# A change to a kernel

A Trainium2 kernel in raw Bass. Each change is traced through the code before it is run; then its result is given, and at the end why.

## The inputs

From the reference program:

~~~python
kernel_name = 'mk_macaron_d1_jaxref_r8_261d13'
~~~

The reference program's inputs, by name, type and shape:

~~~text
L0_attn_resid: float32 [4, 1024, 128]
L0_attn_W_Q: float32 [128, 16, 64]
L0_attn_W_K: float32 [128, 16, 64]
L0_attn_W_V: float32 [128, 16, 64]
L0_attn_W_out: float32 [64, 16, 128]
L0_attn_b_out: float32 [128]
L0_ffn_wqkv: float32 [2, 128, 1536]
L0_ffn_q_scale: float32 [2, 64]
L0_ffn_k_scale: float32 [2, 64]
L0_ffn_wo: float32 [2, 512, 128]
L0_ffn_ln_g: float32 [2, 128]
L0_ffn_ln_b: float32 [2, 128]
L0_ffn_w1: float32 [2, 128, 682]
L0_ffn_b1: float32 [2, 682]
L0_ffn_w2: float32 [2, 341, 128]
L0_ffn_b2: float32 [2, 128]
~~~

## The kernel

This version passes the check below. Parts that the changes do not touch are left out, as marked.

~~~python
from contextlib import ExitStack
import concourse.bass as bass
from concourse import mybir
F32 = mybir.dt.float32
BF16 = mybir.dt.bfloat16
F32R = mybir.dt.float32r
ACT = mybir.ActivationFunctionType
ALU = mybir.AluOpType
AX = mybir.AxisListType
P = 128
BANK = 512
GROUP = BANK // P
# ... lines 13 to 15 left out
def build_program(nc, x_in, wq_t, wk_t, wv, w_out, b_out, wqkv, qk_scale, wo, ln_g, ln_b,
                  w1, b1, w2, b2, rot_cos, rot_sin, local_mask, not_first, causal_mask, identity,
                  out):
    B, TOKENS, DIM = x_in.shape
    T = TOKENS // P
    DEPTH, _, INNER3 = wqkv.shape
    INNER = INNER3 // 3
    DH = qk_scale.shape[3]
    HEADS = INNER // DH
    PAIRS = HEADS // 2
    HID = w2.shape[1]
    HC = (HID + P - 1) // P
    HROWS = [min(P, HID - P * j) for j in range(HC)]
    NT = DEPTH * T
    W = P // 2
    AH = wq_t.shape[1]
    ADH = wq_t.shape[0]
    APAIRS = AH // 2
    CAUSAL_SCALE = float(ADH) ** -0.5
    assert DIM == P and DH == W and ADH == W and B * P == BANK and INNER == BANK
    with ExitStack() as ctx:
        def sb(name, shape, dt=F32, at=ctx):
            return at.enter_context(nc.sbuf_tensor(name, shape, dt))
# ... lines 39 to 41 left out
        ident = sb("ident", [P, P])
# ... lines 43 to 75 left out
        xn = sb("xn", [P, T, P])
        local = ExitStack()
        y = sb("y", [P, B, NT, P], at=local)
        h_hi = sb("h_hi", [P, 2, B, P + 4], F32R, at=local)
# ... lines 80 to 87 left out
        v_cur = sb("v_cur", [P, B, INNER], at=local)
# ... lines 89 to 104 left out
        xn_parts = sb("xn_parts", [P, 2, T * P], F32R, at=causal)
        m_sb = sb("m_sb", [P, 2, APAIRS, 2, P], F32R, at=causal)
        wv_hi = sb("wv_hi", [P, AH * ADH], F32R, at=causal)
        wv_lo = sb("wv_lo", [P, AH * ADH], F32R, at=causal)
        wout_sb = sb("wout_sb", [P, APAIRS, P], at=causal)
        ca_p = sb("ca_p", [P, 2, 2, T * P], at=causal)
# ... lines 111 to 125 left out
        ps_v = bank("ps_v")
        ps_t = bank("ps_t")
        ps_s = bank("ps_s", 2)
        ps_w = bank("ps_w")
# ... lines 130 to 137 left out
        names = """
            ln_stats ln_aggr ln_veps ln_rstd ln_out
            wqkv_hi wqkv_ready w1_hi w1_ready b1_folded b1_ready
            zeroed row_zeroed turned_in h_hi h_ready
            qk_made squared rot_cos rot_sin rotated summed clamped powered scaled
            q_turned k_turned q_ready k_ready s_made max_ready exp_done inverted
            p_lo_turned p_hi_turned pt_lo pt_hi v_made v_ready z_made z_normed z_turned z_ready
            o_made y1_ready
# ... lines 146 to 152 stand in the diff
        v_own = [sem(f"v_own{b}") for b in range(B)]
        v_prev = [sem(f"v_prev{b}") for b in range(B)]
        def wait(eng, s, n):
            if not isinstance(n, int) or n > 0:
                eng.wait_ge(s, n)
# ... lines 158 to 161 left out
        NU = NT * B
# ... lines 163 to 171 left out
        def unit(v):
            return 0 <= v < NU
        def tile(m):
            return 0 <= m < NT
        def pe_stack(pe, p):
            U, N = NU * p, NT * p
            def turn_in(i):
                if i < T:
                    pe.wait_ge(S["ln_out"], T * p + i + 1)
                else:
                    pe.wait_ge(S["y2_done"], N + i - T + 1)
                for b in range(B):
                    mm = pe.transpose(ps_w[:, P * b:P * b + P], y[:, b, i, :], ident[:])
                mm.then_inc(S["turned_in"], 1)
            def fold_bias():
                pe.wait_ge(const_loaded, CONSTS)
                for lay in range(DEPTH):
                    for c_ in range(2):
                        for j in range(HC):
                            at = (2 * lay + c_) * HC + j
                            cols = slice(HID * c_ + P * j, HID * c_ + P * j + HROWS[j])
                            mm = pe.matmul(ps_t[0:HROWS[j], at:at + 1], raw_w1(lay)[:, cols],
                                           b_col[:, lay:lay + 1], start=True, stop=True)
                mm.then_inc(S["b1_folded"], 1)
            for s in range(-1, SLOTS):
                i, k = divmod(s, B)
                lay = min(i, NT - 1) // T
                def project(dst, c_, b):
                    cols = slice(INNER * c_, INNER * c_ + INNER)
                    for n, (part_h, part_w) in enumerate(PARTS):
                        mm = pe.matmul(dst, (h_hi, h_lo)[part_h][:, i % 2, b, 0:P],
                                       (wqkv_hi, wqkv_lo)[part_w][:, lay, cols],
                                       start=(n == 0), stop=(n == len(PARTS) - 1))
                    return mm
# ... lines 206 to 216 left out
                def project_v():
                    wait(pe, S["v_ready"], U + s)
                    project(ps_v[:, :], 2, k).then_inc(S["v_made"], 1)
# ... lines 220 to 239 left out
                def project_out(v):
                    pe.wait_ge(S["z_ready"], U + v + 1)
                    for j in range(PAIRS):
                        mm = pe.matmul(ps_z[:, 0:P], z_t[:, j, :], wo_sb[:, v // B // T, j, :],
                                       start=(j == 0), stop=(j == PAIRS - 1))
                    mm.then_inc(S["o_made"], 1)
# ... lines 246 to 278 left out
                def values(v):
                    m, b = v // B, v % B
                    wait(pe, S["y1_ready"], U + v)
                    pe.wait_ge(S["v_ready"], U + v + 1)
                    pe.wait_ge(v_own[b], 16 * (N + m + 1))
                    wait(pe, v_prev[b], 16 * ((NT - 1) * p + m))
                    pe.wait_ge(S["pt_lo"], U + v + 1)
                    pe.wait_ge(S["pt_hi"], U + v + 1)
                    for h in range(HEADS):
                        for w in range(2):
                            mm = pe.matmul(ps_z[W * w:W * w + W, DH * h:DH * h + DH],
                                           probs_t[:, slot(h), W * w:W * w + W],
                                           (v_mix, v_cur)[w][:, b, DH * h:DH * h + DH],
                                           start=True, stop=True, skip_group_check=True)
                    mm.then_inc(S["z_made"], 1)
# ... lines 294 to 311 left out
                def widen(m, j):
# ... lines 313 to 323 left out
                    for c_, dst in enumerate(wide_banks(j)):
                        cols = slice(HID * c_ + P * j, HID * c_ + P * j + HROWS[j])
                        for n, (part_h, part_w) in enumerate(PARTS):
                            mm = pe.matmul(dst[0:HROWS[j], :], (w1_hi, w1_lo)[part_w][:, m // T, cols],
# ... lines 328 to 377 left out
        def wide_banks(j):
            return ((ps_qk[:, 0:BANK], ps_qk[:, BANK:2 * BANK]), (ps_t, ps_w),
                    (ps_s[:, 0:BANK], ps_s[:, BANK:2 * BANK]))[j]
        def act_stack(act, p):
            U, N = NU * p, NT * p
            sc = nc.scalar
            def place_tile(i):
# ... lines 385 to 391 stand in the diff
                        e = sc.copy(part[W:P, par, :, 0], part[W:P, 1 - par, :, P])
                    else:
                        e = sc.activation(part[W:P, par, :, 0], src[W:P, :, 0], ACT.Copy, scale=0.0)
                e.then_inc(S["h_hi"], 1)
            def split_rest():
                act.wait_ge(const_loaded, CONSTS)
                for lay in range(1, DEPTH):
                    for c_ in range(3):
                        cols = slice(INNER * c_, INNER * c_ + INNER)
# ... lines 401 to 405 left out
            for s in range(-1, SLOTS):
                i, k = divmod(s, B)
                def square():
                    act.wait_ge(S["qk_made"], U + s + 1)
                    wait(act, S["summed"], U + s)
                    sc.activation(sq[:, :, :, :], ps_qk[:, :], ACT.Square).then_inc(S["squared"], 1)
# ... lines 412 to 417 left out
                def p_out(v):
                    act.wait_ge(S["p_lo_turned"], U + v + 1)
                    sc.copy(probs_t[:, 0:GROUP, :], ps_t[:, :]).then_inc(S["pt_lo"], 1)
                    act.wait_ge(S["p_hi_turned"], U + v + 1)
                    sc.copy(probs_t[:, GROUP:HEADS, :], ps_w[:, :]).then_inc(S["pt_hi"], 1)
                def exponentials(v, half):
                    if half == 0:
                        act.wait_ge(S["max_ready"], U + v + 1)
                        wait(act, S["inverted"], U + v - 1)
                    for h in range(GROUP * half, GROUP * half + GROUP):
                        e = sc.activation(probs[:, h, :], ps_s[:, P * h:P * h + P], ACT.Exp,
# ... lines 429 to 440 stand in the diff
                def gelu(m, j):
                    act.wait_ge(S["gv_made"], HC * (N + m) + j + 1)
                    if j == 0:
                        wait(act, S["w2_made"], N + m)
                    sc.activation(u_t[0:HROWS[j], j, :], wide_banks(j)[1][0:HROWS[j], :], ACT.Gelu,
                                  bias=b1_col[0:HROWS[j], m // T, 1, j:j + 1]).then_inc(S["gelu_done"], 1)
                def z_out(v):
                    act.wait_ge(S["z_turned"], U + v + 1)
                    sc.copy(z_t[:, :, :], ps_z[:, :].rearrange("p (j t) -> p j t", j=PAIRS))\
                      .then_inc(S["z_ready"], 1)
                def heads_out():
                    act.wait_ge(S["m_made"], AH - 3)
                    for g, done in enumerate(("m_hi", "m_hi", "ca_pt_act", "ca_exp")):
                        src = (ps_qk, ps_s)[g // 2][:, BANK * (g % 2):BANK * (g % 2) + BANK]
                        sc.copy(m_sb[:, g // 2, GROUP * (g % 2):GROUP * (g % 2) + GROUP, 0, :],
                                src.rearrange("p (h k) -> p h k", h=GROUP)).then_inc(S[done], 1)
# ... lines 457 to 466 stand in the diff
                    exponentials(s - 2, 0)
                if k == 1 and tile(i - 2):
                    hidden_out(i - 2)
                if k == 2 and tile(i + 1):
# ... lines 471 to 478 stand in the diff
                if wide:
                    sc.activation(warm[:, 0:1], eps_t[:, 0:1], ACT.Gelu)
                    gelu(i - 2, 0)
                    gelu(i - 2, 1)
                if unit(s - 3):
                    z_out(s - 3)
                if wide:
                    gelu(i - 2, 2)
                    sc.activation(warm[:, 1:2], eps_t[:, 0:1], ACT.Exp)
                if p == 0 and s == NU + 4:
                    heads_out()
# ... lines 490 to 497 stand in the diff
            v.tensor_copy(ident_bf[:, :], ident[:, :])
            v.tensor_copy(cmask[:, :, :], probs[:, 3:5, :])
            v.tensor_copy(half_ident[:, :, :], probs[:, 5:7, :])
            v.tensor_copy(lmask[:, :, :], probs[:, 0:3, :]).then_inc(masks_ready, 1)
            dve.wait_ge(masks_ready, 1)
        def scale_tables(dve, lay):
            v = nc.vector
            half, tiles = DH // 2, slice(lay * T, lay * T + T)
# ... lines 506 to 513 left out
        def split_wqkv(dve, lay):
            for c_ in range(3):
                cols = slice(INNER * c_, INNER * c_ + INNER)
                dve.wait_ge(S["wqkv_hi"], 3 * lay + c_ + 1)
                nc.vector.tensor_tensor(wqkv_lo[:, lay, cols], raw_wqkv(lay, c_),
                                        wqkv_hi[:, lay, cols], ALU.subtract).then_inc(S["wqkv_ready"], 1)
        def split_w1(dve):
# ... lines 521 to 526 left out
            for lay in range(DEPTH):
                dve.wait_ge(S["w1_hi"], lay + 1)
                v.scalar_tensor_tensor(w1_lo[:, lay, :], raw_w1(lay), g_col[:, lay:lay + 1],
                                       w1_hi[:, lay, :], ALU.mult, ALU.subtract).then_inc(S["w1_ready"], 1)
# ... lines 531 to 548 left out
        def pool_enter(pool, p, t):
# ... lines 550 to 558 left out
            for b in range(B):
                st = g.tensor_scalar(y[:, b, t, :], x[:, b, t, :], ln_mv[:, b, 0:1], ln_rs[:, b:b + 1],
                                     ALU.subtract, ALU.mult)
            st.then_inc(S["ln_out"], 1)
        def dve_stack(dve, p):
            v = nc.vector
            U, N = NU * p, NT * p
# ... lines 566 to 574 stand in the diff
                    dve.wait_ge(S["exp_done"], U + u + 1)
                    wait(dve, S["z_normed"], U + u)
                    v.reciprocal(rinv[:, :], rsum[:, u % 2, :]).then_inc(S["inverted"], 1)
                def q_out(u):
                    dve.wait_ge(S["q_turned"], U + u + 1)
                    v.tensor_copy(q_t[:, u % 2, :, :], ps_t[:, :].rearrange("p (j t) -> p j t", j=PAIRS))\
                     .then_inc(S["q_ready"], 1)
# ... lines 582 to 587 left out
                def rotate_sin():
                    wait(dve, S["rotated"], U + s)
                    half = DH // 2
                    src = ps_qk[:, :].rearrange("p (c h d) -> p c h d", c=2, h=HEADS)
# ... lines 592 to 609 left out
                def row_max(u):
                    dve.wait_ge(S["s_made"], U + u + 1)
                    wait(dve, S["exp_done"], U + u - 1)
                    v.tensor_reduce(nmax[:, u % 2, :], ps_s[:, :].rearrange("p (h c) -> p h c", h=HEADS),
                                    AX.X, ALU.max, negate=True).then_inc(S["max_ready"], 1)
                def norm_z(u):
                    dve.wait_ge(S["z_made"], U + u + 1)
# ... lines 617 to 622 left out
                def hidden_stats(m):
                    dve.wait_ge(S["h2_copied"], h2_count(p, m))
                    dve.wait_ge(S["row_zeroed"], DEPTH * p + m // T + 1)
                    wait(dve, S["hn_ready"], N + m)
                    for b in range(B):
                        st = v.bn_stats(stats[:, b, :], h2[:, b, :])
                    st.then_inc(S["c_stats"], 1)
                    dve.wait_ge(S["c_stats"], N + m + 1)
                    v.memset(spare[:, :], 0.0)
                    for b in range(B):
                        st = v.bn_aggr(mv[:, b, :], stats[:, b, :])
                    st.then_inc(S["c_agg"], 1)
# ... lines 635 to 638 left out
                def gate(m, j):
                    dve.wait_ge(S["gelu_done"], HC * (N + m) + j + 1)
# ... lines 641 to 644 left out
                def add_ffn(m):
                    dve.wait_ge(S["w2_made"], N + m + 1)
# ... lines 647 to 651 left out
                def finish_tile(m):
                    t = into(m)
                    dve.wait_ge(S["y2_done"], N + m + 1)
# ... lines 655 to 665 left out
                def heads_rest():
                    for g, (ready, n, done) in enumerate((("m_hi", 1, "ca_x_added"), ("m_hi", 2, "ca_pt_dve"),
                                                          ("ca_pt_act", 1, "m_lo"), ("ca_exp", 1, "ca_z_ready"))):
                        dve.wait_ge(S[ready], n)
                        src = (ps_qk, ps_s)[g // 2][:, BANK * (g % 2):BANK * (g % 2) + BANK]
                        pairs = slice(GROUP * (g % 2), GROUP * (g % 2) + GROUP)
                        v.tensor_tensor(m_sb[:, g // 2, pairs, 1, :], src.rearrange("p (h k) -> p h k", h=GROUP),
                                        m_sb[:, g // 2, pairs, 0, :], ALU.subtract).then_inc(S[done], 1)
# ... lines 674 to 677 left out
                        scale_tables(dve, 0)
                    continue
                if unit(s - 3):
# ... lines 681 to 696 stand in the diff
                    hidden_rest(i - 2)
                if k == 2 and tile(i + 1):
                    place_rest(i + 1)
                if unit(s):
# ... lines 701 to 713 left out
                if p == 0 and s == NU + 5:
                    dve.wait_ge(S["wv_hi"], 1)
                    v.tensor_tensor(wv_lo[:, :], wv_raw, wv_hi[:, :], ALU.subtract).then_inc(S["wv_lo"], 1)
# ... lines 717 to 729 left out
        def pool_stack(pool, p):
            g = nc.gpsimd
            U, N = NU * p, NT * p
            for s in range(SLOTS):
# ... lines 734 to 759 left out
                def enter_causal(t):
# ... lines 761 to 768 left out
                    if t == T - 1:
                        st.then_inc(S["ca_xn"], 1)
# ... lines 771 to 783 left out
                if k == 2 and tile(i - 1) and (i - 1) % T == 0:
                    if p == 0:
                        pool.wait_ge(S["wqkv_ready"], 3 * DEPTH)
                    wait(pool, S["hn_ready"], N + i - 1)
                    pool.wait_ge(S["scaled"], U + s + 1)
                    g.memset(h2[0:1, :, W:P], 0.0).then_inc(S["row_zeroed"], 1)
                    pool.wait_ge(S["row_zeroed"], DEPTH * p + (i - 1) // T + 1)
        HALF = T // 2
        UNITS = 2 * T
# ... lines 793 to 797 left out
        def score_bank(i):
            return BANK * (i % 2) if i < HALF else 0
        def part_scale(g):
            return CAUSAL_SCALE if g < 2 else 1.0
        def start_bank(g):
            return (ps_s[:, 0:BANK], ps_s[:, BANK:2 * BANK], ps_v, ps_t, ps_w, ps_z,
# ... lines 804 to 827 stand in the diff
                    pe.wait_ge(S["ca_exp"], 1 + UNITS * n + 2 * (i - 1))
                elif tail:
                    pe.wait_ge(S["ca_exp"], 1 + UNITS * n)
# ... lines 831 to 840 left out
                for half in range(2):
                    for h in range(2):
                        r = slice(W * h, W * h + W)
                        mm = pe.matmul((ps_qk, ps_s)[h][:, at + P * i:at + P * i + P], half_ident[r, half, :],
                                       cmask[r, half, :], start=False, stop=(half == 1), skip_group_check=True)
                        if half:
                            mm.then_inc(S["ca_s"], 1)
            def turn(n, i, h):
                pe.wait_ge(S["ca_exp"], 1 + UNITS * n + 2 * i + h + 1)
                for g in range(groups(i)):
                    k = groups_before(i, h, g)
                    dst, read = ((ps_v, "ca_pt_dve"), (ps_t, "ca_pt_act"))[k % 2]
                    pe.wait_ge(S[read], 1 + EV * n + k // 2)
                    for kt in range(GROUP * g, min(i + 1, GROUP * g + GROUP)):
# ... lines 855 to 866 stand in the diff
                    for h in range(2):
                        mm = pe.matmul(ps_z[W * h:W * h + W, P * (i % HALF):P * (i % HALF) + P],
                                       va[:, pair // 2 % 2, kt, P * (pair % 2) + W * h:P * (pair % 2) + W * h + W], ca_pt[:, i % 2, h, kt, :],
                                       start=(kt == 0), stop=(kt == i), skip_group_check=True)
                mm.then_inc(S["ca_pv"], 1)
            def spread_inverses(n, half):
                pe.wait_ge(S["ca_rinv_ready"], 2 * n + half + 1)
                for i in range(HALF * half, HALF * half + HALF):
                    mm = pe.transpose(ps_w[:, P * (i % HALF):P * (i % HALF) + P],
                                      ca_rinv[:, i % HALF, :, :], ident[:])
                mm.then_inc(S["ca_r_made"], 1)
            def project_out(n, pair, half):
                pe.wait_ge(S["ca_z_ready"], 1 + 2 * n + half + 1)
                for i in range(HALF):
                    mm = pe.matmul(ps_w[:, P * i:P * i + P], ca_z[:, P * i:P * i + P],
                                   wout_sb[:, pair, :], start=True, stop=True)
                mm.then_inc(S["ca_o"], 1)
            def project(pair, g, dst=ps_w):
                for m, (part_m, part_x) in enumerate(PARTS):
                    mm = pe.matmul(dst[:, 0:BANK], m_sb[:, g // 2, pair, part_m, :],
                                   xn_parts[:, part_x, BANK * (g % 2):BANK * (g % 2) + BANK],
# ... lines 888 to 956 stand in the diff
                    pe.wait_ge(S["ca_x_added"], 1 + 2 * n)
                spread_inverses(n, 0)
# ... lines 959 to 993 stand in the diff
            def evacuate(n, i, h):
                for g in range(groups(i)):
                    k = groups_before(i, h, g)
                    if k % 2:
                        act.wait_ge(S["ca_pt"], 2 * EV * n + k + 1)
# ... lines 999 to 1030 stand in the diff
                exponential(n, par, 2, 0)
                exponential(n, par, 2, 1)
                if tail:
                    spread_out(n - 1, 1)
                evacuate(n, 1, 0)
                evacuate(n, 1, 1)
                exponential(n, par, 3, 0)
                exponential(n, par, 3, 1)
# ... lines 1039 to 1058 stand in the diff
            def q_rest(n, par, g, src=ps_w):
                dve.wait_ge(S["ca_q_hi"], 4 * n + g + 1)
                cols = slice(BANK * (g % 2), BANK * (g % 2) + BANK)
                v.scalar_tensor_tensor(qm[:, par, g // 2, 1, cols], src[:, 0:BANK], part_scale(g),
                                       qm[:, par, g // 2, 0, cols], ALU.mult, ALU.subtract)\
                 .then_inc(S["ca_q_ready"], 1)
            def evacuate(n, i, h):
                for g in range(groups(i)):
                    k = groups_before(i, h, g)
                    if k % 2 == 0:
                        dve.wait_ge(S["ca_pt"], 2 * EV * n + k + 1)
# ... lines 1070 to 1077 stand in the diff
                dve.wait_ge(S["ca_exp"], 1 + UNITS * n + UNITS // 2 * (half + 1))
                wait(dve, S["ca_r_made"], 1 + 2 * n + half)
                v.reciprocal(ca_inv[:, :, :], ca_rsum[:, par, HALF * half:HALF * half + HALF, :])\
                 .then_inc(S["ca_inverted"], 1)
                dve.wait_ge(S["ca_inverted"], 2 * n + half + 1)
                v.tensor_copy(ca_rinv[:, :, :, :], ca_inv[:, :, :].unsqueeze(3).broadcast_to([P, HALF, 2, W]))\
                 .then_inc(S["ca_rinv_ready"], 1)
            def z_out(n, half):
# ... lines 1086 to 1119 stand in the diff
                evacuate(n, 0, 0)
                evacuate(n, 0, 1)
                if tail:
                    z_out(n - 1, 1)
                row_max(n, par, 3, 0)
                row_max(n, par, 3, 1)
# ... lines 1126 to 1132 stand in the diff
                    q_rest(n + 1, 1 - par, 0)
                row_max(n, par, 4, 0)
                row_max(n, par, 4, 1)
                evacuate(n, 3, 0)
                evacuate(n, 3, 1)
                invert(n, par, 0)
# ... lines 1139 to 1146 stand in the diff
                    q_rest(n + 1, 1 - par, 2)
# ... lines 1148 to 1177 stand in the diff
                    st.then_inc(S["ca_xn"], 1)
                pool.wait_ge(S["ca_xn"], b + 1)
                g.tensor_tensor(x[:, b, :, :], x[:, b, :, :], bout_row[:, :].unsqueeze(1).broadcast_to([P, T, P]),
                                ALU.add).then_inc(S["ca_bias"], 1)
        tables = [(table[:, lay * T:lay * T + T, :, :], base.rearrange("(t p) c d -> p t c d", p=P))
                  for lay in range(DEPTH) for table, base in ((cos_t, rot_cos), (sin_t, rot_sin))]
        def load_rest(sp):
# ... lines 1185 to 1192 left out
            for dst, src in masks:
                sp.dma_start(dst, src).then_inc(mask_loaded, 16)
# ... lines 1195 to 1204 left out
            for dst, src in rest:
                sp.dma_start(dst, src).then_inc(const_loaded, 16)
        def sp_stack(sp, p):
            U, N = NU * p, NT * p
# ... lines 1209 to 1211 left out
            def load_heads():
                sp.wait_ge(S["z_made"], NU)
                for c_, src in enumerate((wq_t, wk_t)):
                    for r in range(2):
                        sp.dma_start(wqk_sb[W * r:W * r + W, c_, :, :],
                                     src.rearrange("k (j r) n -> k r j n", r=2)[:, r, :, :]).then_inc(wqk_loaded, 16)
# ... lines 1218 to 1341 left out
    pair = lambda a, b: np.concatenate([a, b], axis=1)
# ... lines 1343 to 1346 left out
    own, before = np.where(j <= i, 0.0, MASKED), np.where(j >= i, 0.0, MASKED)
# ... lines 1348 to 1385 left out
~~~

## The check

Each version is built for the chip and then run in the instruction-level simulator with its race detector on. The run must end, and the outputs must be finite and agree with the reference within bounds. A version can fail by a data race, a semaphore race, a deadlock, NaN or inf, wrong values, a read of memory that it has not written, or a refusal by the build. The simulator fills memory that was never written with NaN and refuses most reads of bytes that still belong to an earlier tile.

## Change 1, to the kernel above

~~~diff
--- before.py
+++ after.py
@@ -146,7 +146,7 @@
             h2_copied c_stats c_agg c_eps c_rstd hn_ready hn_turned hn_hi hn_ready_t
             gv_made gelu_done u_done w2_made y2_done
             m_made m_hi m_lo wv_hi wv_lo ca_stats ca_aggr ca_veps ca_rstd ca_xn ca_bias
-            ca_turned ca_xn_hi ca_xn_lo ca_proj ca_q_hi ca_q_ready ca_v_ready
+            ca_turned ca_xn_hi ca_xn_lo ca_proj ca_v_made ca_q_hi ca_q_ready ca_v_ready
             ca_s ca_max ca_exp ca_pt ca_pt_dve ca_pt_act ca_pv
             ca_inverted ca_rinv_ready ca_r_made ca_rt_ready ca_z_ready ca_o ca_x_added""".split()
         S = {n: sem(n) for n in names}
@@ -385,7 +385,7 @@
                 act.wait_ge(S["turned_in"], N + i + 1)
                 wait(act, S["h_ready"], N + i)
                 par, src = i % 2, ps_w[:, :].rearrange("p (b t) -> p b t", b=B)
-                sc.copy(h_hi[0:W, par, :, 0:P], src[0:W])
+                sc.copy(h_hi[0:W, par, :, 0:P], src[0:W]).then_inc(S["h_hi"], 1)
                 sc.copy(h_hi[W:P, par, :, 1:P + 1], src[W:P])
                 for part in (h_lo, h_hi):
                     if i % T:
@@ -429,12 +429,12 @@
                                           bias=nmax[:, v % 2, h:h + 1], accum_out=rsum[:, v % 2, h:h + 1])
                     if half:
                         e.then_inc(S["exp_done"], 1)
-                def v_out():
-                    act.wait_ge(S["v_made"], U + s + 1)
-                    if s >= B:
-                        act.wait_ge(S["z_made"], U + s - B + 1)
-                        act.wait_ge(v_prev[k], 16 * ((NT - 1) * p + i))
-                    sc.copy(v_cur[:, k, :], ps_v[:, :]).then_inc(S["v_ready"], 1)
+                def v_out(u):
+                    act.wait_ge(S["v_made"], U + u + 1)
+                    if u >= B:
+                        act.wait_ge(S["z_made"], U + u - B + 1)
+                        act.wait_ge(v_prev[u % B], 16 * ((NT - 1) * p + u // B))
+                    sc.copy(v_cur[:, u % B, :], ps_v[:, :]).then_inc(S["v_ready"], 1)
                 def hidden_out(m):
                     act.wait_ge(S["hn_turned"], N + m + 1)
                     sc.copy(hn_hi[:, :], ps_t[:, :]).then_inc(S["hn_hi"], 1)
@@ -457,10 +457,15 @@
                 if s < 0:
                     place_tile(0)
                     continue
-                if unit(s):
+                late = k in (0, 3)
+                if unit(s) and not late:
                     square()
                 if unit(s - 2):
                     k_out(s - 2)
+                if unit(s) and late:
+                    square()
+                if unit(s - 1):
+                    v_out(s - 1)
                 if unit(s - 3):
                     p_out(s - 3)
                 if unit(s - 2):
@@ -471,8 +476,6 @@
                     place_tile(i + 1)
                 if unit(s - 2):
                     exponentials(s - 2, 1)
-                if unit(s) and k == 0:
-                    v_out()
                 if p == 0 and s == 3:
                     split_rest()
                 wide = k == 3 and tile(i - 2)
@@ -490,8 +493,6 @@
                 if p == 0 and s == NU + 5:
                     act.wait_ge(wv_loaded, 16)
                     sc.copy(wv_hi[:, :], wv_raw).then_inc(S["wv_hi"], 1)
-                if unit(s) and k:
-                    v_out()
         def make_masks(dve):
             v = nc.vector
             dve.wait_ge(mask_loaded, MASKS)
@@ -566,9 +567,10 @@
             for s in range(-1, SLOTS):
                 i, k = divmod(s, B)
                 def place_rest(m):
-                    dve.wait_ge(S["h_hi"], N + m + 1)
                     par, src = m % 2, ps_w[:, :].rearrange("p (b t) -> p b t", b=B)
+                    dve.wait_ge(S["h_hi"], 2 * (N + m) + 1)
                     v.tensor_tensor(h_lo[0:W, par, :, 0:P], src[0:W], h_hi[0:W, par, :, 0:P], ALU.subtract)
+                    dve.wait_ge(S["h_hi"], 2 * (N + m) + 2)
                     v.tensor_tensor(h_lo[W:P, par, :, 1:P + 1], src[W:P], h_hi[W:P, par, :, 1:P + 1],
                                     ALU.subtract).then_inc(S["h_ready"], 1)
                 def invert(u):
@@ -681,16 +683,16 @@
                     invert(s - 3)
                 if unit(s - 2):
                     q_out(s - 2)
+                if k == 0 and tile(i - 2):
+                    hidden_stats(i - 2)
                 if unit(s):
                     rotate_cos()
                 if unit(s - 4):
                     add_attention(s - 4)
-                if k == 0 and tile(i - 2):
-                    hidden_stats(i - 2)
+                if unit(s - 2):
+                    row_max(s - 2)
                 if unit(s):
                     rotate_sin()
-                if unit(s - 2):
-                    row_max(s - 2)
                 if unit(s - 3):
                     norm_z(s - 3)
                 if k == 1 and tile(i - 2):
@@ -804,24 +806,29 @@
                     ps_qk[:, 0:BANK], ps_qk[:, BANK:2 * BANK])[g]
         EV = groups_before(T) // 2
         def causal(eng, start, pair_body, flush):
-            with eng.Fori(0, B) as b:
-                start(b, APAIRS * b)
-                for pair in range(APAIRS):
-                    pair_body(b, pair, APAIRS * b + pair, pair % 2, pair < APAIRS - 1, pair > 0)
-                flush(b, APAIRS * b + APAIRS)
-        def projected(n, pair, g):
-            return 1 + 6 * n + (2 if pair else 0) + g + 1
-        def v_groups(pair):
-            return 2 if pair < APAIRS - 2 else 0
-        def v_evacuated(n, pair):
-            return 2 * n + (4 if pair < APAIRS - 1 else 2)
+            start()
+            for n in range(LAST + 1):
+                pair_body(n, n % APAIRS, n % 2)
+            flush(LAST)
+        LAST = APAIRS * B - 1
+        def v_later(n):
+            couple = n // 2 + 1
+            if n % APAIRS < APAIRS - 2:
+                return couple, 2 * (n % 2)
+            return (couple, 0) if n % APAIRS == APAIRS - 1 and n < LAST else None
+        def v_finish(n):
+            return n // 2 if n and n % APAIRS == 0 else None
+        def enters(n):
+            return n // APAIRS + 1 if n % APAIRS == APAIRS - 2 and n < LAST - 1 else None
+        def v_asked(n):
+            return sum(2 for m in range(n) if v_later(m)) + 4 + sum(2 for m in range(n + 1) if v_finish(m) is not None)
         def pe_causal(pe):
             pe.wait_ge(S["y2_done"], NT)
             def scores(n, par, i, tail):
                 if i == 0:
                     pe.wait_ge(S["ca_q_ready"], 4 * n + 4)
                     if not tail:
-                        pe.wait_ge(S["ca_v_ready"], 2 * n + 4)
+                        pe.wait_ge(S["ca_v_ready"], 4)
                 if i >= HALF:
                     pe.wait_ge(S["ca_exp"], 1 + UNITS * n + 2 * i)
                 elif i >= 2:
@@ -855,12 +862,13 @@
                         mm = pe.transpose(dst[:, P * (kt % GROUP):P * (kt % GROUP) + P],
                                           ca_p[:, i % 2, h, P * kt:P * kt + P], ident[:])
                     mm.then_inc(S["ca_pt"], 1)
-            def values(n, pair, i):
+            def values(n, i):
+                pair = n % APAIRS
                 k = groups_before(i + 1)
                 pe.wait_ge(S["ca_pt_dve"], 1 + EV * n + (k + 1) // 2)
                 pe.wait_ge(S["ca_pt_act"], 1 + EV * n + k // 2)
                 if i == 0:
-                    pe.wait_ge(S["ca_v_ready"], 2 * n + (2 if pair % 2 else 4))
+                    pe.wait_ge(S["ca_v_ready"], 4 * (n // 2) + 4)
                 if i % HALF == 0:
                     pe.wait_ge(S["ca_z_ready"], 1 + 2 * n + i // HALF)
                 for kt in range(i + 1):
@@ -888,69 +896,86 @@
                                    start=(m == 0), stop=(m == len(PARTS) - 1))
                 mm.then_inc(S["ca_proj"], 1)
             def project_v(couple, g, dst=ps_w):
+                pairs = couple % (APAIRS // 2)
                 for kt in range(2 * g, 2 * g + 2):
                     for m, (part_x, part_w) in enumerate(PARTS):
                         mm = pe.matmul(dst[:, 2 * P * (kt % 2):2 * P * (kt % 2) + 2 * P],
                                        xn_parts[:, part_x, P * kt:P * kt + P],
-                                       (wv_hi, wv_lo)[part_w][:, 2 * P * couple:2 * P * couple + 2 * P],
+                                       (wv_hi, wv_lo)[part_w][:, 2 * P * pairs:2 * P * pairs + 2 * P],
                                        start=(m == 0), stop=(m == len(PARTS) - 1))
-                mm.then_inc(S["ca_proj"], 1)
-            def start(b, n):
-                pe.wait_ge(S["ca_exp"], 1 + UNITS * n)
-                pe.wait_ge(S["ca_z_ready"], 1 + 2 * n)
+                mm.then_inc(S["ca_v_made"], 1)
+            def turn_next(b, c):
                 pe.wait_ge(S["ca_xn"], b + 1)
+                for t in range(GROUP * c, GROUP * c + GROUP):
+                    mm = pe.transpose(ps_w[:, P * (t % GROUP):P * (t % GROUP) + P], xn[:, t, :], ident[:])
+                mm.then_inc(S["ca_turned"], 1)
+            def start():
+                pe.wait_ge(S["ca_exp"], 1)
+                pe.wait_ge(S["ca_z_ready"], 1)
+                pe.wait_ge(S["ca_xn"], 1)
                 for t in range(T):
                     mm = pe.transpose(ps_qk[:, P * t:P * t + P], xn[:, t, :], ident[:])
                 mm.then_inc(S["ca_turned"], 1)
-                pe.wait_ge(S["ca_xn_lo"], b + 1)
-                pe.wait_ge(S["ca_pt_dve"], 1 + EV * n)
-                pe.wait_ge(S["ca_pt_act"], 1 + EV * n)
+                pe.wait_ge(S["ca_xn_lo"], 1)
+                pe.wait_ge(S["ca_pt_dve"], 1)
+                pe.wait_ge(S["ca_pt_act"], 1)
                 for g in range(4):
                     project(0, g, start_bank(g))
-                pe.wait_ge(S["ca_x_added"], 1 + 2 * n)
+                pe.wait_ge(S["ca_x_added"], 1)
                 pe.wait_ge(S["wv_lo"], 1)
                 pe.wait_ge(heads_loaded, 16)
                 for g in range(4):
                     project_v(0, g, start_bank(4 + g))
-            def pair_body(b, pair, n, par, ahead, tail):
+            def pair_body(n, pair, par):
+                ahead, tail = n < LAST, n > 0
+                nxt = (pair + 1) % APAIRS
+                later, finish, enter = v_later(n), v_finish(n), enters(n)
                 scores(n, par, 0, tail)
                 scores(n, par, 1, tail)
+                if finish is not None:
+                    pe.wait_ge(S["ca_v_ready"], 4 * finish + 2)
+                    project_v(finish, 2)
                 if tail:
                     turn(n - 1, T - 1, 0)
+                    values(n - 1, T - 2)
                     turn(n - 1, T - 1, 1)
-                    values(n - 1, pair - 1, T - 2)
+                if finish is not None:
+                    pe.wait_ge(S["ca_v_ready"], 4 * finish + 3)
+                    project_v(finish, 3)
                 scores(n, par, 2, tail)
                 turn(n, 0, 0)
                 turn(n, 0, 1)
                 if tail:
-                    values(n - 1, pair - 1, T - 1)
-                    pe.wait_ge(S["ca_v_ready"], v_evacuated(n, pair))
+                    values(n - 1, T - 1)
+                    pe.wait_ge(S["ca_v_ready"], v_asked(n))
+                    if enters(n - 1):
+                        pe.wait_ge(S["ca_xn_lo"], 1 + 2 * enters(n - 1))
                     spread_inverses(n - 1, 1)
                 scores(n, par, 3, tail)
                 turn(n, 1, 0)
                 turn(n, 1, 1)
-                values(n, pair, 0)
+                values(n, 0)
                 if tail:
-                    project_out(n - 1, pair - 1, 1)
+                    project_out(n - 1, (pair - 1) % APAIRS, 1)
                 turn(n, 2, 0)
                 turn(n, 2, 1)
-                values(n, pair, 1)
+                values(n, 1)
                 if ahead:
                     if tail:
                         pe.wait_ge(S["ca_x_added"], 1 + 2 * n)
                     else:
-                        pe.wait_ge(S["ca_v_ready"], 2 * n + 4)
-                    project(pair + 1, 0)
+                        pe.wait_ge(S["ca_v_ready"], 4)
+                    project(nxt, 0)
                 scores(n, par, 4, tail)
                 turn(n, 3, 0)
                 turn(n, 3, 1)
-                values(n, pair, 2)
+                values(n, 2)
                 if ahead:
                     pe.wait_ge(S["ca_q_ready"], 4 * n + 5)
-                    project(pair + 1, 1)
+                    project(nxt, 1)
                 scores(n, par, 5, tail)
                 turn(n, 4, 0)
-                values(n, pair, 3)
+                values(n, 3)
                 if ahead:
                     pe.wait_ge(S["ca_q_ready"], 4 * n + 6)
                 else:
@@ -959,35 +984,41 @@
                 turn(n, 4, 1)
                 if ahead:
                     pe.wait_ge(S["ca_rt_ready"], 2 * n + 1)
-                    project(pair + 1, 2)
+                    project(nxt, 2)
                 scores(n, par, 6, tail)
                 turn(n, 5, 0)
-                values(n, pair, 4)
                 if ahead:
                     pe.wait_ge(S["ca_q_ready"], 4 * n + 7)
                 project_out(n, pair, 0)
+                values(n, 4)
                 turn(n, 5, 1)
                 if ahead:
                     pe.wait_ge(S["ca_x_added"], 1 + 2 * n + 1)
-                    project(pair + 1, 3)
+                    project(nxt, 3)
                 scores(n, par, 7, tail)
                 turn(n, 6, 0)
-                values(n, pair, 5)
-                if v_groups(pair):
+                values(n, 5)
+                if later:
                     pe.wait_ge(S["ca_q_ready"], 4 * n + 8)
-                    project_v(pair // 2 + 1, 2 * (pair % 2))
+                    project_v(later[0], later[1])
+                if enter:
+                    pe.wait_ge(S["ca_q_ready"], 4 * n + 8)
+                    turn_next(enter, 0)
                 turn(n, 6, 1)
-                if v_groups(pair):
-                    pe.wait_ge(S["ca_v_ready"], 2 * n + 5)
-                    project_v(pair // 2 + 1, 2 * (pair % 2) + 1)
-            def flush(b, n):
-                for h in range(2):
-                    turn(n - 1, T - 1, h)
-                values(n - 1, APAIRS - 1, T - 2)
-                values(n - 1, APAIRS - 1, T - 1)
-                pe.wait_ge(S["ca_x_added"], 1 + 2 * n - 1)
-                spread_inverses(n - 1, 1)
-                project_out(n - 1, APAIRS - 1, 1)
+                if later:
+                    pe.wait_ge(S["ca_v_ready"], 4 * later[0] + later[1] + 1)
+                    project_v(later[0], later[1] + 1)
+                if enter:
+                    pe.wait_ge(S["ca_xn_lo"], 2 * enter)
+                    turn_next(enter, 1)
+            def flush(n):
+                turn(n, T - 1, 0)
+                values(n, T - 2)
+                turn(n, T - 1, 1)
+                values(n, T - 1)
+                pe.wait_ge(S["ca_x_added"], 1 + 2 * n + 1)
+                spread_inverses(n, 1)
+                project_out(n, APAIRS - 1, 1)
             causal(pe, start, pair_body, flush)
         def act_causal(act):
             sc = nc.scalar
@@ -999,32 +1030,36 @@
                         k1 = min(i + 1, GROUP * g + GROUP)
                         sc.copy(ca_pt[:, i % 2, h, GROUP * g:k1, :], ps_t[:, 0:P * (k1 - GROUP * g)])\
                           .then_inc(S["ca_pt_act"], 1)
-            def q_out(n, pair, par, g, src=ps_w):
-                act.wait_ge(S["ca_proj"], projected(n, pair, g))
+            def q_out(n, par, g, src=ps_w):
+                act.wait_ge(S["ca_proj"], 1 + 4 * n + g + 1)
                 sc.activation(qm[:, par, g // 2, 0, BANK * (g % 2):BANK * (g % 2) + BANK], src[:, 0:BANK],
                               ACT.Copy, scale=part_scale(g)).then_inc(S["ca_q_hi"], 1)
             def spread_out(n, half):
                 act.wait_ge(S["ca_r_made"], 1 + 2 * n + half + 1)
                 sc.copy(ca_rt[:, :], ps_w[:, :]).then_inc(S["ca_rt_ready"], 1)
-            def start(b, n):
-                act.wait_ge(S["ca_turned"], 1 + b + 1)
+            def start():
+                act.wait_ge(S["ca_turned"], 2)
                 sc.copy(xn_parts[:, 0, :], ps_qk[:, :]).then_inc(S["ca_xn_hi"], 1)
                 for g in range(4):
-                    q_out(n, 0, 0, g, start_bank(g))
+                    q_out(0, 0, g, start_bank(g))
+            def enter_out(b, c):
+                act.wait_ge(S["ca_turned"], 2 * b + c + 1)
+                sc.copy(xn_parts[:, 0, BANK * c:BANK * c + BANK], ps_w[:, :]).then_inc(S["ca_xn_hi"], 1)
             def exponential(n, par, i, h):
                 act.wait_ge(S["ca_max"], UNITS * n + 2 * i + h + 1)
                 at, keys = score_bank(i), (i + 1) * P
                 sc.activation(ca_p[:, i % 2, h, 0:keys], (ps_qk, ps_s)[h][:, at:at + keys], ACT.Exp,
                               bias=ca_nmax[:, par, i, h:h + 1],
                               accum_out=ca_rsum[:, par, i, h:h + 1]).then_inc(S["ca_exp"], 1)
-            def pair_body(b, pair, n, par, ahead, tail):
+            def pair_body(n, pair, par):
+                ahead, tail, enter = n < LAST, n > 0, enters(n)
                 exponential(n, par, 0, 0)
                 if tail:
                     evacuate(n - 1, T - 1, 0)
                 exponential(n, par, 0, 1)
+                exponential(n, par, 1, 0)
                 if tail:
                     evacuate(n - 1, T - 1, 1)
-                exponential(n, par, 1, 0)
                 exponential(n, par, 1, 1)
                 evacuate(n, 0, 0)
                 evacuate(n, 0, 1)
@@ -1039,20 +1074,24 @@
                 evacuate(n, 2, 0)
                 evacuate(n, 2, 1)
                 if ahead:
-                    q_out(n + 1, pair + 1, 1 - par, 0)
+                    q_out(n + 1, 1 - par, 0)
                 for i in range(HALF, T):
                     evacuate(n, i - 1, 0)
                     exponential(n, par, i, 0)
-                    exponential(n, par, i, 1)
                     if i == 5:
                         spread_out(n, 0)
+                    if i == 7 and enter:
+                        enter_out(enter, 0)
+                    exponential(n, par, i, 1)
                     evacuate(n, i - 1, 1)
                     if ahead and i < 7:
-                        q_out(n + 1, pair + 1, 1 - par, i - 3)
-            def flush(b, n):
+                        q_out(n + 1, 1 - par, i - 3)
+                if enter:
+                    enter_out(enter, 1)
+            def flush(n):
                 for h in range(2):
-                    evacuate(n - 1, T - 1, h)
-                spread_out(n - 1, 1)
+                    evacuate(n, T - 1, h)
+                spread_out(n, 1)
             causal(act, start, pair_body, flush)
         def dve_causal(dve):
             v = nc.vector
@@ -1070,8 +1109,8 @@
                         k1 = min(i + 1, GROUP * g + GROUP)
                         v.tensor_copy(ca_pt[:, i % 2, h, GROUP * g:k1, :], ps_v[:, 0:P * (k1 - GROUP * g)])\
                          .then_inc(S["ca_pt_dve"], 1)
-            def v_out(n, pair, couple, g, at, src=ps_w):
-                dve.wait_ge(S["ca_proj"], projected(n, pair, 4 + at))
+            def v_out(couple, g, src=ps_w):
+                dve.wait_ge(S["ca_v_made"], 4 * couple + g + 1)
                 v.tensor_copy(va[:, couple % 2, 2 * g:2 * g + 2, :], src[:, 0:BANK])\
                  .then_inc(S["ca_v_ready"], 1)
             def invert(n, par, half):
@@ -1086,34 +1125,47 @@
                 dve.wait_ge(S["ca_rt_ready"], 2 * n + half + 1)
                 dve.wait_ge(S["ca_pv"], T * n + HALF * (half + 1))
                 v.tensor_tensor(ca_z[:, :], ps_z[:, :], ca_rt[:, :], ALU.mult).then_inc(S["ca_z_ready"], 1)
-            def x_add(b, n, half):
+            def x_add(n, half):
+                b = n // APAIRS
                 dve.wait_ge(S["ca_o"], 2 * n + half + 1)
                 dve.wait_ge(S["ca_bias"], b + 1)
                 dve.wait_ge(S["ca_x_added"], 1 + 2 * n + half)
-                tiles = x[:, bass.ds(b, 1), HALF * half:HALF * half + HALF, :]
+                tiles = x[:, b:b + 1, HALF * half:HALF * half + HALF, :]
                 v.tensor_tensor(tiles, tiles, ps_w[:, :], ALU.add).then_inc(S["ca_x_added"], 1)
-            def start(b, n):
-                dve.wait_ge(S["ca_xn_hi"], b + 1)
+            def start():
+                dve.wait_ge(S["ca_xn_hi"], 1)
                 v.tensor_tensor(xn_parts[:, 1, :], ps_qk[:, :], xn_parts[:, 0, :], ALU.subtract)\
                  .then_inc(S["ca_xn_lo"], 1)
                 for g in range(4):
-                    q_rest(n, 0, g, start_bank(g))
+                    q_rest(0, 0, g, start_bank(g))
                 for g in range(4):
-                    v_out(n, 0, 0, g, g, start_bank(4 + g))
+                    v_out(0, g, start_bank(4 + g))
+            def enter_rest(b, c):
+                dve.wait_ge(S["ca_xn_hi"], 2 * b + c)
+                cols = slice(BANK * c, BANK * c + BANK)
+                v.tensor_tensor(xn_parts[:, 1, cols], ps_w[:, :], xn_parts[:, 0, cols], ALU.subtract)\
+                 .then_inc(S["ca_xn_lo"], 1)
             def row_max(n, par, i, h):
                 dve.wait_ge(S["ca_s"], UNITS * n + 2 * i + h + 1)
                 at, keys = score_bank(i), (i + 1) * P
                 v.tensor_reduce(ca_nmax[:, par, i, h:h + 1], (ps_qk, ps_s)[h][:, at:at + keys],
                                 AX.X, ALU.max, negate=True).then_inc(S["ca_max"], 1)
-            def pair_body(b, pair, n, par, ahead, tail):
+            def pair_body(n, pair, par):
+                ahead, tail = n < LAST, n > 0
+                later, finish, enter = v_later(n), v_finish(n), enters(n)
                 row_max(n, par, 0, 0)
                 row_max(n, par, 0, 1)
+                if finish is not None:
+                    v_out(finish, 2)
                 if tail:
                     evacuate(n - 1, T - 1, 0)
                 row_max(n, par, 1, 0)
                 row_max(n, par, 1, 1)
                 if tail:
                     evacuate(n - 1, T - 1, 1)
+                if finish is not None:
+                    v_out(finish, 3)
+                if tail:
                     invert(n - 1, 1 - par, 1)
                 row_max(n, par, 2, 0)
                 row_max(n, par, 2, 1)
@@ -1126,7 +1178,7 @@
                 evacuate(n, 1, 0)
                 evacuate(n, 1, 1)
                 if tail:
-                    x_add(b, n - 1, 1)
+                    x_add(n - 1, 1)
                 evacuate(n, 2, 0)
                 evacuate(n, 2, 1)
                 if ahead:
@@ -1139,8 +1191,8 @@
                 if ahead:
                     q_rest(n + 1, 1 - par, 1)
                 row_max(n, par, 5, 0)
+                evacuate(n, 4, 0)
                 row_max(n, par, 5, 1)
-                evacuate(n, 4, 0)
                 z_out(n, 0)
                 evacuate(n, 4, 1)
                 if ahead:
@@ -1148,30 +1200,34 @@
                 row_max(n, par, 6, 0)
                 row_max(n, par, 6, 1)
                 evacuate(n, 5, 0)
-                x_add(b, n, 0)
+                x_add(n, 0)
                 evacuate(n, 5, 1)
                 if ahead:
                     q_rest(n + 1, 1 - par, 3)
                 row_max(n, par, 7, 0)
                 row_max(n, par, 7, 1)
                 evacuate(n, 6, 0)
-                if v_groups(pair):
-                    v_out(n + 1, pair + 1, pair // 2 + 1, 2 * (pair % 2), 0)
+                if later:
+                    v_out(later[0], later[1])
+                if enter:
+                    enter_rest(enter, 0)
                 evacuate(n, 6, 1)
-                if v_groups(pair):
-                    v_out(n + 1, pair + 1, pair // 2 + 1, 2 * (pair % 2) + 1, 1)
-            def flush(b, n):
+                if later:
+                    v_out(later[0], later[1] + 1)
+                if enter:
+                    enter_rest(enter, 1)
+            def flush(n):
                 for h in range(2):
-                    evacuate(n - 1, T - 1, h)
-                invert(n - 1, 1, 1)
-                z_out(n - 1, 1)
-                x_add(b, n - 1, 1)
+                    evacuate(n, T - 1, h)
+                invert(n, 1, 1)
+                z_out(n, 1)
+                x_add(n, 1)
             causal(dve, start, pair_body, flush)
         def pool_causal(pool):
             g = nc.gpsimd
             for b in range(B):
                 if b:
-                    pool.wait_ge(S["ca_turned"], 1 + b)
+                    pool.wait_ge(S["ca_turned"], 2 * b)
                     for t in range(T):
                         st = g.tensor_scalar(xn[:, t, :], x[:, b, t, :], ca_mv[:, b, t, 0:1],
                                              ca_rstd[:, b, t:t + 1], ALU.subtract, ALU.mult)
~~~

### Trace

1. Hunks in order.
 - Names: adds `ca_v_made`.
 - `place_tile`/`place_rest`: `h_hi` counts 2 per tile; DVE subtracts partitions 0:64 of `ps_w` earlier.
 - `v_out(u)`: runs one slot later on ACT; for k in (0, 3), `square` follows `k_out`.
 - DVE stack: `hidden_stats` ahead of `rotate_cos`, `row_max` ahead of `rotate_sin`.
 - Causal: `Fori` over b is unrolled to n = 0..LAST; new `v_later`, `v_finish`, `enters`, `v_asked`.
 - PE: `turn_next` through `ps_w`; V counts move from `ca_proj` to `ca_v_made`; `values` shifted.
 - ACT: `enter_out`; exponentials and `spread_out` shifted.
 - DVE: `enter_rest`, finishing `v_out`, `evacuate(n, 4, 0)` shifted.
 - Pool: waits `ca_turned` at 2b.

2. `h_hi`. Tile m starts at 2(N+m); the first copy makes +1 and the last halo op +2. `place_rest` waits for exactly these: 1 and 2 for m=0, 3 and 4 for m=1. Can DVE collide with ACT on `ps_w`? DVE reads `src[0:W]`, quadrants 0-1, while ACT reads `src[W:P]`, quadrants 2-3. The Trainium skill's PSUM page says different quadrants of one bank may be accessed together, measured clean. The `h_lo` writes are also disjoint: DVE on 0:64, ACT's column 0 on 64:128. `h_ready` stays on DVE's second op, and ACT reads the old halo after `wait(act, S["h_ready"], N + i)`.

3. Late `v_out`. In slot s ACT evacuates unit s-1. `project_v` in slot s asks for `v_ready` U+s, which is that evacuation. It needs `v_made` of s-1 (PE slot s-1) and, for u >= 4, `z_made` of unit s-5. `z_out(s-4)` in slot s-1 already implies `values(s-4)`, so s-5 is older. `values(v)` wants `v_ready` U+v+1; its P is evacuated at v+3, after `v_out(v)` at v+1. The last unit is drained at s=NU, and slots run past NU+5. The PE slot order and SP's loop are left out; no printed wait makes a cycle.

4. `square` after `k_out` for k 0 and 3: `k_out(s-2)` depends on the turned k of an older unit, and DVE does `q_out(s-2)` first. `hidden_stats(i-2)` at k=0 covers units s-8..s-5; `add_attention(s-5)` ran in slot s-1, and Pool's row zeroing in slot s-2. `row_max(s-2)` needs q and k of s-2, and `exp_done` of s-3, from ACT slot s-1. None of these visibly needs `rotate_sin(s)`.

5. Causal sizes: B=4; the code's indices give T=8 and APAIRS=8 (`heads_out` fills pairs 0..7), so LAST=31. V counts: start gives 4. n=0..5 add couples 1..3, reaching 16; n=6 adds none; n=7 does couple 4 groups 0,1, reaching 18; n=8 finishes groups 2,3, reaching 20, then couple 5 makes 22. `v_asked`: n=1 gives 2+4=6; n=7 gives 12+4=16; n=8 gives 14+4+2=20; n=9 gives 16+4+2=22. All equal the production. `v_out` waits `4 * couple + g + 1` on a fresh counter, in the same order. n=31 yields None for later, finish and enters.

6. `va` reuse. Couple 4 lands in slot 0 during n=7, while pairs 6,7 read slot 1. Couple 5 lands in slot 1 at the end of n=8; PE issued `values(7, 7)` earlier in that body, and matmuls complete in order, so `ca_v_made` covers it. `values(8, 0)` waits for 20. Weights use `couple % 4`, so couple 4 takes columns of couple 0.

7. `ca_proj` now counts 4 per n over its base of 1: `q_out(n, ...)` waits 1+4n+g+1, giving 2 for n=0 g=0 and 34 for n=8 g=0. Consistent.

8. Entering batch b=1 at n=6. Is `xn_parts` still read? `project(7, g)` is all issued before `turn_next`, and no V is projected in n=6. Scores take q and k: `part_scale` scales g<2 only, so g//2 selects q or k in `qm`; lines 831-840 are left out. ACT overwrites after `ca_turned`, which completes behind those projections. Counts: `ca_turned` is 2 after start, then 3 and 4; `enter_out` waits 3, 4. `ca_xn_hi` goes 1,2,3; `enter_rest` waits 2, 3. `ca_xn_lo` goes 1,2,3; PE waits 2 before the second half and 3 at n=7 before `spread_inverses`. For b=3 these are 7/8, 6/7 and 6/7. Pool waits 2, 4, 6 before refilling `xn`: each is the full previous read.

9. Does the entry deadlock? ACT sits in `enter_out(1, 0)` before `exponential(6, 7, 1)`. PE reaches `turn_next` after scores 7, `turn(6,0)` and `values(5)`, none needing that exponential; `ca_q_ready` 4n+8=32 comes from `q_rest` before `row_max` 7. Then DVE `enter_rest` 0, PE half 1, ACT after `evacuate(6, 1)`. No cycle.

10. Body n=8. PE: scores 0,1; wait 18; V group 2; turn(7,7,0); values(7,6); turn(7,7,1); wait 19; V group 3. DVE follows the same sequence: `v_out` 2, evacuation, row maxima, evacuation, `v_out` 3, `invert`. Scores 0,1 wait only for the previous pair's exponentials. `ps_w` was last evacuated at count 18, and the next spread waits for 20.

11. `exponential(n, 1, 0)` now precedes `evacuate(n-1, 7, 1)`. It writes `ca_p[:, 1, 0]`, read by turn(n-1,7,0), groups k=20,21. ACT's previous `evacuate(…, 0)` waited for k=21, so that read ended. `exponential(n, 1, 1)` still follows the wait for k=23.

12. `values(n-1, 6)` needs 10 evacuations on each engine, done at the end of n-1; it reads `ca_pt` slot 0 while turn 7 fills slot 1, whose reader `values(5)` went before. `values(n, 4)` still precedes turn(6,0). At i=5 `spread_out` before `exponential(5,1)` depends on `invert(n,0)` and `values(3)`, both ahead. DVE's `evacuate(4,0)` needs exponential 4.

13. Residual state: `project_out` uses `(pair - 1) % APAIRS` = 7 at n=8; `x_add(7, 1)` picks b=0. The wait for `ca_x_added` 1+2n guards `ps_w` before the next projection. `flush(31)` inverts parity 1, right for an odd n. `tiles` keeps its four-dimensional shape with a plain slice.

14. Nothing printed breaks. The riskiest new access is the overwrite of `xn_parts` at n=6; `act.wait_ge(S["ca_turned"], 2 * b + c + 1)` closes it, with PE's `ca_xn_lo` wait at n=7 guarding the new reads. The early `ps_w` read by DVE is closed by quadrants. The left-out stack order on PE and SP remains the main uncertainty. The forecast is a pass.

Verdict before the run: it passes the check (chance of passing: 80 in 100).

### Result

The version passed the check. It also gave the right result on a Trainium2 chip.

## Why change 1 passed

A near version failed with a data race:

~~~text
RaceCondition: Single-core race (core 0)
WRITE(ca_p) without proper synchronization with prior op READ(ca_p) which is PE instruction #5373, but this WRITE is only synchronized with PE instructions through #5358.
Prior Instruction I-7637 :  PE Matmult wait:S[ca_pt_dve]>=12 out=[dt.float32@ps_v_set:[[512, 128], [1, 128]]] in=[dt.float32@ident_set:[[128, 128], [1, 128]], dt.float32@ca_p_set+3072:[[4096, 128], [1, 128]]] start_tensor_calc=True stop_tensor_calc=True is_transpose=True tile_size=(128, 128) tile_position=(0, 0) 
[cut]
~~~

From that version to this one:

~~~diff
--- before.py
+++ after.py
@@ -1059,7 +1059,7 @@
                 exponential(n, par, 0, 1)
                 exponential(n, par, 1, 0)
-                exponential(n, par, 1, 1)
                 if tail:
                     evacuate(n - 1, T - 1, 1)
+                exponential(n, par, 1, 1)
                 evacuate(n, 0, 0)
                 evacuate(n, 0, 1)
~~~

The tightest place is ACT's `pair_body`. `exponential(n, par, 1, 1)` overwrites `ca_p[:, 1, 1]`, the half that `turn(n - 1, T - 1, 1)` reads on PE. The rule comes from the code and the message: the overwrite needs a wait reached only after those transposes complete.

For n=1 the turn's groups are k=22 and 23. ACT's `evacuate(0, 7, 1)` handles k=23 and waits `act.wait_ge(S["ca_pt"], 2 * EV * n + k + 1)`, which is 24. The passing version keeps this call before the exponential.

The near version wrote first. ACT had then waited only for `ca_pt` 22, from the h=0 half. The exponential's own `ca_max` wait does not help. PE issues `scores(n, par, 1, tail)` before that turn, and DVE computes `row_max(n, par, 1, 1)` before its `evacuate(n - 1, T - 1, 1)`.

The message fits the h=1 turn. `ca_p_set+3072` is 2048 for slot 1 plus 1024 for h=1, and `wait:S[ca_pt_dve]>=12` is 1 + 0 + 22//2, so the read is `turn(0, 7, 1)`, k=22. The cut hides the writer, likely `exponential(1, 1, 1, 1)`. The near version on a chip: not run.

`exponential(n, par, 1, 0)` may move early because the h=0 evacuation waits for k=21.

The trace in hindsight. The forecast was right. Step 11 decided it: it named both halves of `ca_p` slot 1, and its line "`exponential(n, 1, 1)` still follows the wait for k=23" is the order the near version lost. Step 4 does not give `row_max`'s own wait in one place: "`exp_done` of s-3, from ACT slot s-1". The wait in `row_max(s-2)` is for U+s-3, which unit s-4 meets, in ACT slot s-2. Step 10 says that scores 0 and 1 "wait only for the previous pair's exponentials"; `scores` at i=0 also waits for `ca_q_ready` 4n+4, which the previous body's `q_rest` calls meet, so its conclusion stands. Steps 3 and 4 rested partly on left-out PE and Pool lines, and step 8 on left-out score lines. The pass settles the doubt about stack order for the simulator; the separate chip run gave the right result.

To carry over. When an overwrite of a double-buffered tile moves ahead of an evacuation on the same engine, check whether the evacuation's wait was the only proof that the other engine had finished reading that half, and check each half separately.
